# A change to a kernel

A Trainium2 kernel in raw Bass. Each change is traced through the code before it is run; then its result is given, and at the end why.

## The inputs

From the reference program:

~~~python
kernel_name = 'mk_early_fusion_d1_tok_img512_r4_da2184'
~~~

The reference program's inputs, by name, type and shape:

~~~text
x: float32 [16, 3, 224, 224]
txt: float32 [16, 128, 128]
L0_tok_W: float32 [128, 2352]
L0_tok_b: float32 [128]
L0_tok_class_token: float32 [1, 128]
L0_tok_pos_embed: float32 [65, 128]
L0_attn_Wqk: float32 [128, 256]
L0_attn_bqk: float32 [256]
L0_attn_lepe_w: float32 [128, 1, 3]
L0_attn_lepe_b: float32 [128]
L0_ffn_gate_w: float32 [8, 128]
L0_ffn_biases: float32 [8]
L0_ffn_w1: float32 [8, 128, 256]
L0_ffn_w3: float32 [8, 128, 256]
L0_ffn_w2: float32 [8, 256, 128]
L0_ffn_sw1: float32 [128, 256]
L0_ffn_sw3: float32 [128, 256]
L0_ffn_sw2: float32 [256, 128]
~~~

## The kernel

This version passes the check below. Parts that the changes do not touch are left out, as marked.

~~~python
import numpy as np
import concourse.bass as bass
from concourse import mybir
from contextlib import ExitStack
F32 = mybir.dt.float32
F32R = mybir.dt.float32r
BF16 = mybir.dt.bfloat16
I32 = mybir.dt.int32
U32 = mybir.dt.uint32
ALU = mybir.AluOpType
ACT = mybir.ActivationFunctionType
AX = mybir.AxisListType
P = 128
B, CH, IMG, GRID = 16, 3, 224, 8
PATCH = IMG // GRID
IN_D = CH * PATCH * PATCH
KB = IN_D // P
KR = IN_D - KB * P
D = 128
NP_, NT = GRID * GRID, 128
SEQ = 1 + NP_ + NT
NTOK = B * SEQ
H, HD = 8, 16
G = B // 2
LN_EPS, Z_EPS = 1e-5, 1e-6
E, HID = 8, 256
J = 3 * G + 1
CLS = J - 1
NID = J * P
CAP = 3328
TILES = (2 * NTOK - E) // P + E
# ... lines 32 to 45 left out
C_IOTA = C_ONES + E
C_HALF = C_IOTA + TILES
C_SPLIT = C_HALF + 6
C_VALID = C_SPLIT + 4
NCONST = C_VALID + 1
# ... lines 51 to 59 left out
    for half, at in enumerate((1 + np.arange(P) // 2, 1 + NP_ + np.arange(P))):
# ... lines 61 to 78 left out
def build(nc, patches, txt, w_tok, cls, pos, wqk, bqk, small, gate_b,
# ... lines 80 to 83 left out
    with ctx:
# ... lines 85 to 88 left out
        def sem(name):
            return ctx.enter_context(nc.semaphore(name))
        def sems(name, n):
            return [sem(f"{name}{i}") for i in range(n)]
        cst = sb("cst", [P, NCONST])
# ... lines 94 to 101 left out
        wqk_sb = sb("wqk_sb", [P, 2 * D])
# ... lines 103 to 106 left out
        bq = sb("bq", [4, 2 * D], BF16)
        gateb_sb = sb("gateb_sb", [P, E])
        tri_b = sb("tri_b", [P, P], BF16)
        ones_b = sb("ones_b", [P, P], BF16)
        base_b = sb("base_b", [1, 4, E], BF16)
        cosx = sb("cosx", [P, 3, 2 * D])
        sinx = sb("sinx", [P, 3, 2 * D])
        w13 = sb("w13", [P, E, 2 * HID])
        w2_sb = sb("w2_sb", [P, E, 2, D])
        sw13 = sb("sw13", [P, 2 * HID])
        sw2_sb = sb("sw2_sb", [P, 2, D])
# ... lines 118 to 120 left out
        hrow = sb("hrow", [P, J, D])
        st1, st2 = sb("st1", [P, J, 6]), sb("st2", [P, J, 6])
        mv1, mv2 = sb("mv1", [P, J, 2]), sb("mv2", [P, J, 2])
        lv1, lv2 = sb("lv1", [P, J]), sb("lv2", [P, J])
        rs1, rs2 = sb("rs1", [P, J]), sb("rs2", [P, J])
        nm1, nm2 = sb("nm1", [P, J]), sb("nm2", [P, J])
        xrow = [sb(f"xrow{i}", [P, 3, D]) for i in range(2)]
        xm = [sb(f"xm{i}", [P, 2, D]) for i in range(2)]
        xT = [sb(f"xT{i}", [P, 2 * SEQ]) for i in range(2)]
        att = sb("att", [P, 5, 3, 2 * D])
        ex, ft, cc, ss, rr = (att[:, i, :, :] for i in range(5))
        qq = sb("qq", [P, 2, SEQ, 2])
# ... lines 133 to 136 left out
        zl, zr = sb("zl", [P, 2 * SEQ]), sb("zr", [P, 2 * SEQ])
        ot = sb("ot", [P, 2 * SEQ])
        hl = [sb(f"hl{i}", [P, 2 * SEQ]) for i in range(2)]
# ... lines 140 to 145 left out
        kc = sb("kc", [P, 1])
        kv_c = sb("kv_c", [P, D])
        bank = [pb(f"bank{i}") for i in range(8)]
        GATE_AT, PLACE_AT, TOTAL_AT = 400, 440, 480
# ... lines 150 to 179 left out
        sh_s = [sb(f"sh_s{m}", [P, 3 * P]) for m in range(2)]
        sh_h = [sb(f"sh_h{m}", [P, 3 * P]) for m in range(2)]
# ... lines 182 to 192 left out
        YC = 6
        CHUNKS = [(a, min(a + YC, J)) for a in range(0, J, YC)]
# ... lines 195 to 201 stand in the diff
        cls_dve, cls_act, cls_pe = sem("cls_dve"), sem("cls_act"), sem("cls_pe")
        C_STAT, C_NM, C_FT, C_KVC = 1, 2, 3, 4
        C_LV, C_RS, C_ROW, C_COL, C_EX, C_SET = 1, 2, 3, 6, 7, 10
        C_ROWT, C_QK, C_QKT, C_KV = 1, 2, 3, 4
# ... lines 206 to 215 stand in the diff
        den_done, num_done, zl_done, zr_done, ot_done = (
            sem(n) for n in ("den_done", "num_done", "zl_done", "zr_done", "ot_done"))
        lc_done, tap_done, hl_done, s_done = sem("lc_done"), sem("tap_done"), sem("hl_done"), sem("s_done")
        sr_done, h2_done = sem("sr_done"), sem("h2_done")
        bs2, st2_done, lv2_done, rs2_done, nm2_done, x2_done = (
            sem(n) for n in ("bs2", "st2_done", "lv2_done", "rs2_done", "nm2_done", "x2_done"))
# ... lines 222 to 226 left out
        sh_up, sh_act, sh_mul, sh_down, sh_add = (
            sem(n) for n in ("sh_up", "sh_act", "sh_mul", "sh_down", "sh_add"))
# ... lines 229 to 237 left out
        def after(eng, s, value):
            if not isinstance(value, int) or value > 0:
                eng.wait_ge(s, value)
        def tiles_of(g):
            return list(range(3 * g, 3 * g + 3)) + ([CLS] if g == G - 1 else [])
        def rows_of(j):
# ... lines 244 to 253 stand in the diff
        def slot(u, back):
            return (u - back) % SLOTS
# ... lines 256 to 273 left out
        def out_views(c):
# ... lines 275 to 281 left out
            return views + [(o[1:1 + NP_, :, g, :], hrow[:, 3 * g, :]) for g in range(g0, g1)]
        @block.sync
        def _(sp):
# ... lines 285 to 305 stand in the diff
            for e in range(E):
                row = sp.value_load(tab_p[0:1, e:e + 1], min_val=0, max_val=E * CAP - P)
                sp.dma_start(xs_dram[bass.ds(row, P), :], pad[:]).then_inc(padded, 16)
            sp.wait_ge(scattered, 16 * 2 * J)
            sp.wait_ge(padded, 16 * (E + 1))
# ... lines 311 to 326 left out
            for c, (a, b) in enumerate(CHUNKS):
                rows = rows_of(a)
# ... lines 329 to 338 left out
        def _(act):
            A = nc.scalar.activation
            act.dma_start(cls_in[:, 0, :], cls[:, :].broadcast_to([B, D])).then_inc(s_cls, 16)
            act.dma_start(cls_in[:, 1, :], pos[0:1, :].broadcast_to([B, D])).then_inc(s_cls, 16)
            act.dma_start(cst[:], consts[:, :]).then_inc(s_cst, 16)
            act.dma_start(wqk_sb[:], wqk[:, :]).then_inc(s_wqk, 16)
            act.dma_start(bq_in[:], bqk[:, :].broadcast_to([4, 2 * D])).then_inc(s_bq, 16)
            act.dma_start(posb[:], pos[1:1 + P, :]).then_inc(s_pos, 16)
            act.dma_start(hrow[:, 1:3, :], txt[0:2].rearrange("b t d -> t b d")).then_inc(txt_loaded[0], 16)
            act.dma_start(cols[:], small[:, :]).then_inc(s_cols, 16)
# ... lines 349 to 359 stand in the diff
                nc.scalar.copy(x2T[:, 3 * P * g:3 * P * g + 3 * P], bank[6][:, 0:3 * P]).then_inc(x2T_done, 1)
            def columns1(g):
                act.wait_ge(xt_turned, g + 1)
                after(act, hl_done, g - 1)
                nc.scalar.copy(xT[g % 2][:, 2:2 * SEQ], bank[2][:, 0:2 * (SEQ - 1)]).then_inc(xT_done, 1)
            def scores(g):
# ... lines 366 to 375 stand in the diff
                act.wait_ge(xT_done, g + 1)
                after(act, s_done, g - 1)
                A(hl[g % 2][:], xT[g % 2][:], ACT.Identity, bias=cols[:, 3:4], scale=cols[:, 1:2]).then_inc(lc_done, 1)
            def queries(g):
                act.wait_ge(qT_done, g + 1)
                after(act, num_done, g)
# ... lines 382 to 411 stand in the diff
            def norm2(g):
                act.wait_ge(nm2_done, g + 1)
                for j in range(3 * g, 3 * g + 3):
                    last = A(xd[:, j, :, 0:D], hrow[:, j, :].rearrange("p (o d) -> p o d", o=1).broadcast_to([P, 2, D]),
                             ACT.Identity, bias=nm2[:, j:j + 1], scale=rs2[:, j:j + 1])
                last.then_inc(x2_done, 1)
# ... lines 418 to 422 left out
            A(xcls[:], hrow[0:B, CLS, :], ACT.Identity, bias=nm1[0:B, CLS:J], scale=rs1[0:B, CLS:J]).then_inc(cls_act, 1)
            act.wait_ge(cls_pe, C_ROWT)
            nc.scalar.copy(xclsT[:], bank[6][:, 0:B]).then_inc(cls_act, 1)
            for i in range(2):
                nc.scalar.copy(xT[i][:, 0:2], bank[6][:, 0:2]).then_inc(cls_act, 1)
            act.wait_ge(cls_pe, C_QK)
            A(ex_c[:], bank[1][0:B, 0:2 * D], ACT.Exp, bias=-1.0).then_inc(cls_act, 1)
            act.wait_ge(cls_pe, C_QKT)
            for i in range(2):
# ... lines 432 to 471 stand in the diff
                last = A(lv2[0:rows, at], mv2[0:rows, at, 1], ACT.Ln, bias=LN_EPS)
            last.then_inc(lv2_done, 1)
            act.wait_ge(lv2_done, G)
            for rows, at in last_tiles:
# ... lines 476 to 507 stand in the diff
                at, q = slot(u, 0), u % 2
                act.wait_ge(up_done[at], turns(n, u, 0))
                after(act, hm_done[slot(u, 2)], turns(n, u, 2))
                A(hs[q][:], bank[2 + q][:, 0:HID], ACT.Silu).then_inc(silu_done[at], 1)
# ... lines 512 to 537 left out
            for c, (a, b) in enumerate(CHUNKS):
                rows = rows_of(a)
# ... lines 540 to 548 left out
        def _(pool):
# ... lines 550 to 566 left out
            for g in range(G):
# ... lines 568 to 571 left out
                for j in tiles_of(g):
                    rows = rows_of(j)
# ... lines 574 to 592 left out
        def _(dve):
# ... lines 594 to 599 left out
            def tile_stats(st, mv, tiles, s, seen):
                for j in tiles:
                    V.bn_stats(st[0:rows_of(j), j, :], hrow[0:rows_of(j), j, :]).then_inc(s, 1)
                seen[0] += len(tiles)
                dve.wait_ge(s, seen[0])
                for j in tiles:
                    last = V.bn_aggr(mv[0:rows_of(j), j, :], st[0:rows_of(j), j, :])
                return last
            seen1, seen2 = [0], [0]
            def less_mean(nm, mv, rs, rows, at):
# ... lines 610 to 617 stand in the diff
            def patch_stats(g):
                dve.wait_ge(hp_done, g + 1)
# ... lines 620 to 664 stand in the diff
            def attended(g):
                dve.wait_ge(zr_done, g + 1)
                dve.wait_ge(num_done, g + 1)
                V.tensor_tensor(ot[:], bank[4][:, 0:2 * SEQ], zr[:], ALU.mult).then_inc(ot_done, 1)
# ... lines 669 to 680 left out
            def choices(g):
# ... lines 682 to 700 left out
                first = 0 if g > 0 else 1
# ... lines 702 to 733 left out
            V.scalar_tensor_tensor(out=bq[:], in0=bq_h[:, 2, :], scalar=split[:, 2:3], in1=bq_sel[:, 1, :],
                                   op0=ALU.mult, op1=ALU.add).then_inc(bq_done, 1)
            V.tensor_copy(tri_b[:], cst[:, C_TRI:C_TRI + P]).then_inc(small_set, 1)
# ... lines 737 to 742 stand in the diff
            dve.wait_ge(s_pos, 16)
            patch_rows(0)
            patch_stats(0)
# ... lines 746 to 751 stand in the diff
            dve.wait_ge(cls_dve, C_KVC)
# ... lines 753 to 790 stand in the diff
                    V.tensor_tensor(hrow[:, 3 * c:3 * c + 3, :], bank[3][:, 0:3 * D].rearrange("p (t d) -> p t d", t=3),
                                    hrow[:, 3 * c:3 * c + 3, :], ALU.add).then_inc(sh_add, 1)
                else:
                    V.tensor_tensor(hrow[0:B, CLS, :], bank[3][0:B, 0:D], hrow[0:B, CLS, :], ALU.add).then_inc(sh_add, 1)
            def remainder_w13(e):
# ... lines 796 to 804 stand in the diff
            dve.wait_ge(h2_done, G + 1)
            tile_stats(st2, mv2, [CLS], bs2, seen2).then_inc(st2_done, 1)
            positions(G - 2)
            dve.wait_ge(rs2_done, G)
            dve.wait_ge(st2_done, G + 1)
# ... lines 810 to 813 left out
            for j in tiles_of(G - 1):
                rows = rows_of(j)
# ... lines 816 to 831 stand in the diff
            def every_tile(ap):
                return ap.rearrange("p (o e) -> p o e", o=1).broadcast_to([P, TILES, E])
            iota = cst[:, C_IOTA:C_IOTA + TILES]
# ... lines 835 to 838 left out
            then(V.tensor_tensor_scan(te[:], cst[:, C_ONES:C_ONES + E], tf[:], 0.0, ALU.mult, ALU.add))
# ... lines 840 to 846 stand in the diff
            then(V.tensor_scalar(t_r[:, 0, :], t_e[:], float(CAP), None, ALU.mult))
            then(V.scalar_tensor_tensor(out=t_r[:, 1, :], in0=t_s[:], scalar=float(P), in1=t_r[:, 0, :],
                                        op0=ALU.mult, op1=ALU.add))
# ... lines 850 to 853 left out
            then(V.tensor_tensor(tn[:], n_e[:], cst[:, C_BASE:C_BASE + E], ALU.add))
            V.tensor_copy(tab_p[:], tn[:]).then_inc(tab_done, 1)
            shared_add(4)
# ... lines 857 to 875 stand in the diff
            dve.reg_mov(sent_reg, 0)
# ... lines 877 to 914 left out
            for c, (a, b) in enumerate(CHUNKS):
                rows = rows_of(a)
# ... lines 917 to 924 left out
                V.tensor_tensor(hrow[0:rows, a:b, :], hrow[0:rows, a:b, :], y_rows[0:rows, 1, a:b, :], ALU.add
                                ).then_inc(fin_done, 1)
# ... lines 927 to 934 stand in the diff
                for k in range(first, min(end, KB)):
                    if g == 0 and k in FIRST_AT:
                        pe.wait_ge(first_loaded[FIRST_AT[k]], 32)
                    M(bank[7][:, 0:D], xp[p][:, k, :], wt[:, k, :], start=(k == 0), stop=False)
                if end > KB:
                    if g == 0:
                        pe.wait_ge(s_wtok, 32)
# ... lines 942 to 962 stand in the diff
                T(bank[3][:, 0:P], s_all[:, g, 2:2 + P], ident)
# ... lines 964 to 969 left out
            def feature_rows(ps, src):
                T(ps[:, 0:P], src[:, 0, 0:D], ident)
# ... lines 972 to 991 stand in the diff
                             start=False, stop=(b == 1))
                last.then_inc(kv_done, 1)
            def attend(g):
# ... lines 995 to 1000 stand in the diff
                pe.wait_ge(qrc_done, g + 1)
                for b in range(2):
                    last = M(of_batch(bank[4][:, 0:2 * SEQ], b), kvm[:, b, :], qq[:, 1, :, b], start=True, stop=True)
                last.then_inc(num_done, 1)
            def turn_second(g):
                pe.wait_ge(x2_done, g + 1)
                after(pe, pr_done, g)
                for t, j in enumerate(tiles_of(g)):
                    rows = rows_of(j)
                    last = T(bank[6][:, P * t:P * t + rows], xd[0:rows, j, 0, 0:D], ident[0:rows, 0:rows])
                last.then_inc(x2_turned, 1)
            def gate(g):
                pe.wait_ge(x2T_done, g + 1)
                for t, j in enumerate(tiles_of(g)):
                    rows = rows_of(j)
                    last = M(bank[6][0:rows, GATE_AT + E * t:GATE_AT + E * t + E], x2T[:, P * j:P * j + rows], gate_sb,
                             start=True, stop=True)
                last.then_inc(gate_done, 1)
            def place(g):
                n = len(tiles_of(g))
                pe.wait_ge(both_done, g + 1)
                ps = bank[6][:, PLACE_AT:PLACE_AT + n * E]
# ... lines 1023 to 1029 left out
                if g == G - 1:
                    last = M(bank[6][:, TOTAL_AT:TOTAL_AT + E], ones_b[:], total[:], start=True, stop=True)
                last.then_inc(place_done, 1)
# ... lines 1033 to 1046 stand in the diff
            last.then_inc(cls_pe, 1)
# ... lines 1048 to 1079 stand in the diff
            def shared_down(c):
                n = shared_cols(c)[1]
                after(pe, sh_add, c)
                if c == 0:
                    pe.wait_ge(h2_done, G + 1)
                pe.wait_ge(sh_mul, 2 * c + 2)
                for t in range(max(n // P, 1)):
                    rows = min(n, P)
                    for m in range(2):
# ... lines 1089 to 1110 stand in the diff
            shared_down(SH - 1)
            pe.wait_ge(sh_add, SH)
# ... lines 1113 to 1132 left out
            def up(n, u):
                at, q = slot(u, 2), u % 2
                first = expert_at(u, 2)
# ... lines 1136 to 1147 left out
            def down(n, u):
                at, q = slot(u, 4), u % 2
                w = w2_sb[:].rearrange("p e k d -> p (e k d)")
                first = expert_at(u, 4)
# ... lines 1152 to 1205 left out
~~~

## The check

Each version is built for the chip and then run in the instruction-level simulator with its race detector on. The run must end, and the outputs must be finite and agree with the reference within bounds. A version can fail by a data race, a semaphore race, a deadlock, NaN or inf, wrong values, a read of memory that it has not written, or a refusal by the build. The simulator fills memory that was never written with NaN and refuses most reads of bytes that still belong to an earlier tile. The race detector takes semaphore waits and drains, with what follows from them, as order. Queue order serves between TensorE's matmuls and transposes, except in the row-tile case below; on another engine it does not order a compute instruction's write after an earlier compute instruction's read, whatever the distance. It also counts as data races, when nothing orders them, two engines on one PSUM bank and 32-partition quadrant, reads included; two matmuls from different row tiles of one tiling mode into one bank and quadrant; and two Pool instructions in which different Q7 cores both read or both write the same 16 partitions, the cores being counted from each operand's start partition. A wait on an engine's compute instruction covers its earlier compute instructions. Most reads of SBUF or PSUM bytes last written under another tensor's name are refused, padding included.

## Change 1, to the kernel above

~~~diff
--- before.py
+++ after.py
@@ -195,7 +195,7 @@
         first_loaded = sems("first_loaded", len(FIRST))
         s_cst, s_wtok, s_cls, s_pos, s_wqk, s_bq, s_cols, s_ids, s_wexp = (
             sem(n) for n in ("s_cst", "s_wtok", "s_cls", "s_pos", "s_wqk", "s_bq", "s_cols", "s_ids", "s_wexp"))
-        x_loaded, txt_loaded = sems("x_loaded", 2), sems("txt_loaded", G)
+        x_loaded, txt_loaded = sems("x_loaded", 2), sems("txt_loaded", 3)
         ones_set, turns_set, pad_set, ids_ready = sem("ones_set"), sem("turns_set"), sem("pad_set"), sem("ids_ready")
         chain = sem("chain")
         small_set, bq_done = sem("small_set"), sem("bq_done")
@@ -206,10 +206,12 @@
         tok_done, hp_done = sem("tok_done"), sem("hp_done")
         bs1, st1_done, lv1_done, rs1_done, nm1_done, xrow_done = (
             sem(n) for n in ("bs1", "st1_done", "lv1_done", "rs1_done", "nm1_done", "xrow_done"))
+        stx_done, lvx_done, rsx_done, nmx_done, xtext_done = (
+            sem(n) for n in ("stx_done", "lvx_done", "rsx_done", "nmx_done", "xtext_done"))
         xm_done, xt_turned, xT_done = sem("xm_done"), sem("xt_turned"), sem("xT_done")
         qka_done, qkb_done, exa_done, exb_done, fta_done, ftb_done = (
             sem(n) for n in ("qka_done", "qkb_done", "exa_done", "exb_done", "fta_done", "ftb_done"))
-        cs_done, rr_done = sem("cs_done"), sem("rr_done")
+        cs_done, rr_done, ks_done = sem("cs_done"), sem("rr_done"), sem("ks_done")
         qT_done, qrT_done, qc_done, qrc_done = sem("qT_done"), sem("qrT_done"), sem("qc_done"), sem("qrc_done")
         kv_done, kst_done, kvt_done, kvm_done, ksm_done = (
             sem(n) for n in ("kv_done", "kst_done", "kvt_done", "kvm_done", "ksm_done"))
@@ -244,10 +246,12 @@
             return B if j == CLS else P
         def text_cols(ap, at, b):
             return ap[:, at:at + 2 * NT].rearrange("p (t b) -> p t b", b=2)[:, :, b]
+        def texts_of(ap, first, end):
+            return ap[:, 3 * first:3 * end].rearrange("p (g t) -> p g t", t=3)[:, :, 1:3]
         def of_batch(ap, b):
             return ap.rearrange("p (t b) -> p t b", b=2)[:, :, b]
         def up_banks(c, m):
-            return [(0, 1), (4, 5), (2, 7)][(2 * c + m) % 3]
+            return [(0, 1), (2, 7), (4, 5)][(2 * c + m) % 3]
         SH = G + 1
         def shared_cols(c):
             return (384 * c, 384) if c < G else (CLS * P, B)
@@ -285,21 +289,30 @@
             w_of_block = w_tok[0:KB * P, :].rearrange("(q k) h -> q k h", k=KB)
             def patches_of(g):
                 return patches[g * IN_D:g * IN_D + KB * P, :].rearrange("(q k) t -> q k t", k=KB)
-            def load_text(g):
-                sp.dma_start(hrow[:, 3 * g + 1:3 * g + 3, :], txt[2 * g:2 * g + 2].rearrange("b t d -> t b d")
-                             ).then_inc(txt_loaded[g], 16)
             for i, (a, b) in enumerate(FIRST):
                 sp.dma_start(wt[:, a:b, :], w_of_block[:, a:b, :]).then_inc(first_loaded[i], 16)
                 sp.dma_start(xp[0][:, a:b, :], patches_of(0)[:, a:b, :]).then_inc(first_loaded[i], 16)
             sp.dma_start(wt_rest[:], w_tok[KB * P:IN_D + 1, :]).then_inc(s_wtok, 16)
             sp.wait_ge(ones_set, 2)
             sp.dma_start(xr[0][0:KR, :], patches[KB * P:IN_D, :]).then_inc(s_wtok, 16)
+            sp.dma_start(hrow[:, 4:6, :], txt[2:4].rearrange("b t d -> t b d")).then_inc(txt_loaded[1], 16)
             for g in range(1, G):
                 p = g % 2
                 after(sp, tok_done, g - 1)
                 sp.dma_start(xp[p], patches_of(g)).then_inc(x_loaded[p], 16)
                 sp.dma_start(xr[p][0:KR, :], patches[g * IN_D + KB * P:(g + 1) * IN_D, :]).then_inc(x_loaded[p], 16)
-                load_text(g)
+                if g == 1:
+                    texts = txt[4:B].rearrange("(g b) t d -> t g b d", b=2)
+                    rows = hrow[:, 6:CLS, :].rearrange("p (g t) d -> p g t d", t=3)
+                    for b in range(2):
+                        sp.dma_start(rows[:, :, 1 + b, :], texts[:, :, b, :]).then_inc(txt_loaded[2], 16)
+                if g == 2:
+                    sp.dma_start(sw13[:, 0:HID], sw1[:, :]).then_inc(s_wexp, 16)
+                    sp.dma_start(sw13[:, HID:2 * HID], sw3[:, :]).then_inc(s_wexp, 16)
+                    sp.dma_start(sw2_sb[:], sw2.rearrange("(k q) d -> q k d", q=P)).then_inc(s_wexp, 16)
+                    sp.dma_start(w13[:, :, 0:HID], w1.rearrange("e d h -> d e h")).then_inc(s_wexp, 16)
+                    sp.dma_start(w13[:, :, HID:2 * HID], w3.rearrange("e d h -> d e h")).then_inc(s_wexp, 16)
+                    sp.dma_start(w2_sb[:], w2.rearrange("e (k q) d -> q e k d", q=P)).then_inc(s_wexp, 16)
             sp.wait_ge(pad_set, 2)
             sp.dma_start(xs_dram[E * CAP:, :], pad[:]).then_inc(padded, 16)
             sp.wait_ge(tab_done, 1)
@@ -349,11 +362,12 @@
             act.dma_start(gateb_sb[:], gate_b[:, :].broadcast_to([P, E])).then_inc(s_cols, 16)
             act.dma_start(dest_sb[:], dests[:, :]).then_inc(s_ids, 16)
             act.preload_act_table_set("natural_log_exp_and_others")
+            def inverse_log(g):
+                act.wait_ge(den_done, g + 1)
+                A(zl[:], bank[5][:, 0:2 * SEQ], ACT.Ln, bias=Z_EPS).then_inc(zl_done, 1)
             def inverse(g):
-                act.wait_ge(den_done, g + 1)
+                act.wait_ge(zl_done, g + 1)
                 after(act, ot_done, g)
-                A(zl[:], bank[5][:, 0:2 * SEQ], ACT.Ln, bias=Z_EPS).then_inc(zl_done, 1)
-                act.wait_ge(zl_done, g + 1)
                 A(zr[:], zl[:], ACT.Exp, scale=-1.0).then_inc(zr_done, 1)
             def columns2(g):
                 act.wait_ge(x2_turned, g + 1)
@@ -366,10 +380,11 @@
                 act.wait_ge(gate_done, g + 1)
                 nc.scalar.copy(sc[:, 3 * g:3 * g + 3, :], bank[6][:, GATE_AT:GATE_AT + 3 * E].rearrange(
                     "p (j e) -> p j e", e=E)).then_inc(sc_done, 1)
-            def exps(g):
+            def exps_most(g):
                 act.wait_ge(qka_done, g + 1)
                 after(act, ftb_done, g)
                 A(ex[:, 0:2, :], bank[0][:].rearrange("p (t c) -> p t c", t=2), ACT.Exp, bias=-1.0).then_inc(exa_done, 1)
+            def exps_rest(g):
                 act.wait_ge(qkb_done, g + 1)
                 A(ex[:, 2, :], bank[1][:, 0:2 * D], ACT.Exp, bias=-1.0).then_inc(exb_done, 1)
             def centre_tap(g):
@@ -382,30 +397,45 @@
                 nc.scalar.copy(qq[:, 0, 1:SEQ, :].rearrange("p t b -> p (t b)"), bank[2][:, 0:2 * (SEQ - 1)]).then_inc(qc_done, 1)
             def turned_queries(g):
                 act.wait_ge(qrT_done, g + 1)
+                after(act, num_done, g)
                 nc.scalar.copy(qq[:, 1, 1:SEQ, :].rearrange("p t b -> p (t b)"), bank[3][:, 0:2 * (SEQ - 1)]).then_inc(qrc_done, 1)
-            def rstd(g, st_done, mv, lv, rs, lv_done, rs_done):
-                act.wait_ge(st_done, g + 1)
+            def rstd1(g):
+                act.wait_ge(st1_done, g + 1)
+                at = slice(3 * g, 3 * g + 1)
+                A(lv1[:, at], mv1[:, at, 1], ACT.Ln, bias=LN_EPS).then_inc(lv1_done, 1)
+                act.wait_ge(lv1_done, g + 1)
+                A(rs1[:, at], lv1[:, at], ACT.Exp, scale=-0.5).then_inc(rs1_done, 1)
+            def rstd_texts(turn, first, end):
+                act.wait_ge(stx_done, end)
+                A(texts_of(lv1, first, end), texts_of(mv1[:, :, 1], first, end), ACT.Ln, bias=LN_EPS).then_inc(lvx_done, 1)
+                act.wait_ge(lvx_done, turn)
+                A(texts_of(rs1, first, end), texts_of(lv1, first, end), ACT.Exp, scale=-0.5).then_inc(rsx_done, 1)
+            def rstd2(g):
+                act.wait_ge(st2_done, g + 1)
                 at = slice(3 * g, 3 * g + 3)
-                A(lv[:, at], mv[:, at, 1], ACT.Ln, bias=LN_EPS).then_inc(lv_done, 1)
-                act.wait_ge(lv_done, g + 1)
-                A(rs[:, at], lv[:, at], ACT.Exp, scale=-0.5).then_inc(rs_done, 1)
-            def rstd1(g):
-                rstd(g, st1_done, mv1, lv1, rs1, lv1_done, rs1_done)
-            def rstd2(g):
-                rstd(g, st2_done, mv2, lv2, rs2, lv2_done, rs2_done)
+                A(lv2[:, at], mv2[:, at, 1], ACT.Ln, bias=LN_EPS).then_inc(lv2_done, 1)
+                act.wait_ge(lv2_done, g + 1)
+                A(rs2[:, at], lv2[:, at], ACT.Exp, scale=-0.5).then_inc(rs2_done, 1)
             def key_sums(g):
                 act.wait_ge(kst_done, g + 1)
                 for b in range(2):
                     last = A(ksm[:, b, :], mask, ACT.Copy, scale=kst[:, b:b + 1])
                 last.then_inc(ksm_done, 1)
-            def norm1(g):
+            def row1(g, t):
+                j = 3 * g + t
+                return A(xrow[g % 2][:, t, :], hrow[:, j, :], ACT.Identity, bias=nm1[:, j:j + 1], scale=rs1[:, j:j + 1])
+            def norm_texts(g):
+                act.wait_ge(nmx_done, min(g, 2) + 1)
+                after(act, kv_done, g - 1)
+                row1(g, 1)
+                row1(g, 2).then_inc(xtext_done, 1)
+            def norm_patches(g):
                 act.wait_ge(nm1_done, g + 1)
                 after(act, kv_done, g - 1)
-                for t in range(3):
-                    j = 3 * g + t
-                    last = A(xrow[g % 2][:, t, :], hrow[:, j, :], ACT.Identity, bias=nm1[:, j:j + 1], scale=rs1[:, j:j + 1])
-                last.then_inc(xrow_done, 1)
+                row1(g, 0).then_inc(xrow_done, 1)
+            def by_turns(g):
                 act.wait_ge(xrow_done, g + 1)
+                after(act, kv_done, g - 1)
                 for b in range(2):
                     last = A(xm[g % 2][:, b, :], xrow[g % 2][:, 0, :], ACT.Copy, scale=cst[:, C_HALF + b:C_HALF + b + 1])
                 last.then_inc(xm_done, 1)
@@ -432,40 +462,51 @@
                 nc.scalar.copy(qq[:, i, 0, :], bank[6][:, 32:34]).then_inc(cls_act, 1)
             nc.scalar.copy(kc[:], bank[6][:, 64:65]).then_inc(cls_act, 1)
             act.wait_ge(s_cols, 32)
-            rstd1(0)
-            norm1(0)
-            act.dma_start(sw13[:, 0:HID], sw1[:, :]).then_inc(s_wexp, 16)
-            act.dma_start(sw13[:, HID:2 * HID], sw3[:, :]).then_inc(s_wexp, 16)
-            act.dma_start(sw2_sb[:], sw2.rearrange("(k q) d -> q k d", q=P)).then_inc(s_wexp, 16)
-            act.dma_start(w13[:, :, 0:HID], w1.rearrange("e d h -> d e h")).then_inc(s_wexp, 16)
-            act.dma_start(w13[:, :, HID:2 * HID], w3.rearrange("e d h -> d e h")).then_inc(s_wexp, 16)
-            act.dma_start(w2_sb[:], w2.rearrange("e (k q) d -> q e k d", q=P)).then_inc(s_wexp, 16)
-            for i in range(G):
+            for i in range(-1, G):
                 if i >= 1:
                     inverse(i - 1)
-                if i >= 2:
-                    columns2(i - 2)
-                columns1(i)
-                if i >= 2:
-                    scores(i - 2)
-                exps(i)
-                centre_tap(i)
-                queries(i)
+                if i >= 0:
+                    exps_most(i)
+                    by_turns(i)
+                    exps_rest(i)
+                    centre_tap(i)
                 if i >= 1:
                     rstd2(i - 1)
-                turned_queries(i)
+                if i + 1 < G:
+                    if i < 2:
+                        rstd_texts(i + 2, i + 1, G if i == 1 else i + 2)
+                    norm_texts(i + 1)
+                if i >= 1:
+                    norm2(i - 1)
+                if i >= 0:
+                    queries(i)
+                if i >= 1:
+                    columns2(i - 1)
                 if i + 1 < G:
                     rstd1(i + 1)
-                key_sums(i)
+                    norm_patches(i + 1)
+                if i >= 0:
+                    key_sums(i)
                 if i >= 1:
-                    norm2(i - 1)
+                    scores(i - 1)
+                if i >= 0:
+                    turned_queries(i)
                 if i + 1 < G:
-                    norm1(i + 1)
+                    columns1(i + 1)
+                if i >= 0:
+                    inverse_log(i)
+            def shared_silu(c, m):
+                n = shared_cols(c)[1]
+                act.wait_ge(sh_up, 2 * c + m + 1)
+                after(act, sh_mul, 2 * c - 1 + m)
+                A(sh_s[m][:, 0:n], bank[up_banks(c, m)[0]][:, 0:n], ACT.Silu).then_inc(sh_act, 1)
             inverse(G - 1)
+            act.preload_act_table(ACT.Silu)
             act.wait_ge(s_done, G)
             nc.scalar.copy(s_col[:].rearrange("p (g b) -> p g b", b=2), s_all[:, :, 0:2]).then_inc(s_done, 1)
-            columns2(G - 2)
-            scores(G - 2)
+            shared_silu(0, 0)
+            shared_silu(0, 1)
+            act.preload_act_table_set("natural_log_exp_and_others")
             act.wait_ge(st2_done, G + 1)
             last_tiles = [(P, slice(3 * (G - 1), CLS)), (B, slice(CLS, J))]
             for rows, at in last_tiles:
@@ -476,32 +517,26 @@
                 last = A(rs2[0:rows, at], lv2[0:rows, at], ACT.Exp, scale=-0.5)
             last.then_inc(rs2_done, 1)
             act.preload_act_table(ACT.Silu)
-            def shared_silu(c):
-                n = shared_cols(c)[1]
-                for m in range(2):
-                    act.wait_ge(sh_up, 2 * c + m + 1)
-                    after(act, sh_mul, 2 * c - 1 + m)
-                    A(sh_s[m][:, 0:n], bank[up_banks(c, m)[0]][:, 0:n], ACT.Silu).then_inc(sh_act, 1)
             def round_w13(e):
                 part = slice(e * 2 * HID, (e + 1) * 2 * HID)
                 nc.scalar.copy(w13_h[:, part], w13_flat[:, part]).then_inc(wh_done, 1)
             act.wait_ge(s_wexp, 96)
-            shared_silu(0)
+            shared_silu(1, 0)
             act.wait_ge(x2_turned, G)
             nc.scalar.copy(x2T[:, 3 * P * (G - 1):3 * P * (G - 1) + 3 * P + B], bank[6][:, 0:3 * P + B]).then_inc(x2T_done, 1)
             for j in tiles_of(G - 1):
                 rows = rows_of(j)
                 nc.scalar.copy(xd[0:rows, j, 1, 0:D], xd[0:rows, j, 0, 0:D]).then_inc(twice_done, 1)
-            shared_silu(1)
+            shared_silu(1, 1)
             act.wait_ge(gate_done, G)
             nc.scalar.copy(sc[:, 3 * (G - 1):CLS, :], bank[6][:, GATE_AT:GATE_AT + 3 * E].rearrange("p (j e) -> p j e", e=E))
             nc.scalar.copy(sc[0:B, CLS, :], bank[6][0:B, GATE_AT + 3 * E:GATE_AT + 4 * E]).then_inc(sc_done, 1)
-            shared_silu(2)
-            round_w13(0)
-            for c in range(3, SH):
-                shared_silu(c)
-                for e in range(c - 2, E if c == SH - 1 else c - 1):
-                    round_w13(e)
+            for c in range(2, SH):
+                shared_silu(c, 0)
+                shared_silu(c, 1)
+                if c >= 3:
+                    for e in range(2 * (c - 3), min(2 * (c - 2), E)):
+                        round_w13(e)
             sent_reg = act.alloc_register("sent")
             act.reg_mov(sent_reg, 0)
             def gate(n, u):
@@ -610,8 +645,12 @@
                 return V.scalar_tensor_tensor(out=nm[0:rows, at], in0=mv[0:rows, at, 0], scalar=-1.0, in1=rs[0:rows, at],
                                               op0=ALU.mult, op1=ALU.mult)
             def text_stats(g):
-                dve.wait_ge(txt_loaded[g], 16)
-                tile_stats(st1, mv1, [3 * g + 1, 3 * g + 2], bs1, seen1)
+                dve.wait_ge(txt_loaded[min(g, 2)], 32 if g >= 2 else 16)
+                tile_stats(st1, mv1, [3 * g + 1, 3 * g + 2], bs1, seen1).then_inc(stx_done, 1)
+            def mean_texts(turn, first, end):
+                dve.wait_ge(rsx_done, turn)
+                V.scalar_tensor_tensor(out=texts_of(nm1, first, end), in0=texts_of(mv1[:, :, 0], first, end), scalar=-1.0,
+                                       in1=texts_of(rs1, first, end), op0=ALU.mult, op1=ALU.mult).then_inc(nmx_done, 1)
             def patch_rows(g):
                 dve.wait_ge(tok_done, g + 1)
                 V.tensor_tensor(hrow[:, 3 * g, :], bank[7][:, 0:D], posb[:], ALU.mult).then_inc(hp_done, 1)
@@ -620,45 +659,49 @@
                 tile_stats(st1, mv1, [3 * g], bs1, seen1).then_inc(st1_done, 1)
             def mean1(g):
                 dve.wait_ge(rs1_done, g + 1)
-                less_mean(nm1, mv1, rs1, P, slice(3 * g, 3 * g + 3)).then_inc(nm1_done, 1)
+                less_mean(nm1, mv1, rs1, P, slice(3 * g, 3 * g + 1)).then_inc(nm1_done, 1)
             def mean2(g):
                 dve.wait_ge(rs2_done, g + 1)
                 less_mean(nm2, mv2, rs2, P, slice(3 * g, 3 * g + 3)).then_inc(nm2_done, 1)
-            def elu(g):
+            def elu_most(g):
                 dve.wait_ge(exa_done, g + 1)
-                after(dve, kv_done, g)
+                after(dve, ks_done, g)
                 V.scalar_tensor_tensor(out=ft[:, 0:2, :], in0=ex[:, 0:2, :], scalar=1.0,
                                        in1=bank[0][:].rearrange("p (t c) -> p t c", t=2),
                                        op0=ALU.min, op1=ALU.max).then_inc(fta_done, 1)
+            def elu_rest(g):
                 dve.wait_ge(exb_done, g + 1)
                 V.scalar_tensor_tensor(out=ft[:, 2, :], in0=ex[:, 2, :], scalar=1.0, in1=bank[1][:, 0:2 * D],
                                        op0=ALU.min, op1=ALU.max).then_inc(ftb_done, 1)
             def turn_parts(g):
                 dve.wait_ge(fta_done, g + 1)
                 dve.wait_ge(ftb_done, g + 1)
-                V.tensor_tensor(cc[:], ft[:], cosx[:], ALU.mult)
                 f = ft[:].rearrange("p t (h a e) -> p (t h) a e", a=2, e=HD // 2)
                 V.tensor_tensor(ss[:].rearrange("p t (h a e) -> p (t h) a e", a=2, e=HD // 2), f[:, :, ::-1, :],
-                                sinx[:].rearrange("p t (h a e) -> p (t h) a e", a=2, e=HD // 2), ALU.mult
-                                ).then_inc(cs_done, 1)
+                                sinx[:].rearrange("p t (h a e) -> p (t h) a e", a=2, e=HD // 2), ALU.mult)
+                V.tensor_tensor(cc[:], ft[:], cosx[:], ALU.mult).then_inc(cs_done, 1)
             def turn(g):
                 dve.wait_ge(cs_done, g + 1)
+                after(dve, kv_done, g)
+                after(dve, qrT_done, g)
                 V.tensor_tensor(rr[:], cc[:], ss[:], ALU.add).then_inc(rr_done, 1)
             def heads(g):
                 dve.wait_ge(kv_done, g + 1)
                 after(dve, num_done, g)
+                after(dve, ksm_done, g)
                 V.tensor_tensor(kst[:], bank[4][:, 2 * D:2 * D + 2], kc[:].broadcast_to([P, 2]), ALU.add).then_inc(kst_done, 1)
                 V.tensor_tensor(kvt[:], bank[4][:, 0:2 * D].rearrange("p (b c) -> p b c", b=2),
                                 mask.rearrange("p (o c) -> p o c", o=1).broadcast_to([P, 2, D]), ALU.mult).then_inc(kvt_done, 1)
                 dve.wait_ge(kvt_done, g + 1)
                 V.tensor_tensor(kvm[:], kvt[:], kv_c[:].rearrange("p (o c) -> p o c", o=1).broadcast_to([P, 2, D]),
                                 ALU.add).then_inc(kvm_done, 1)
-            def taps(g):
-                x, y = xT[g % 2], hl[g % 2]
+            def tap_before(g):
+                x, y, n = xT[g % 2], hl[g % 2], 2 * (SEQ - 1)
                 dve.wait_ge(lc_done, g + 1)
-                n = 2 * (SEQ - 1)
                 V.scalar_tensor_tensor(out=y[:, 2:2 + n], in0=x[:, 0:n], scalar=cols[:, 0:1], in1=y[:, 2:2 + n],
                                        op0=ALU.mult, op1=ALU.add).then_inc(tap_done, 1)
+            def tap_behind(g):
+                x, y, n = xT[g % 2], hl[g % 2], 2 * (SEQ - 1)
                 dve.wait_ge(tap_done, g + 1)
                 V.scalar_tensor_tensor(out=y[:, 0:n], in0=x[:, 2:2 + n], scalar=cols[:, 2:3], in1=y[:, 0:n],
                                        op0=ALU.mult, op1=ALU.add).then_inc(hl_done, 1)
@@ -737,6 +780,7 @@
             V.tensor_copy(base_b[:], cst[0:1, C_BASE:C_BASE + E].rearrange("p (o e) -> p o e", o=1)
                           .broadcast_to([1, 4, E])).then_inc(small_set, 1)
             text_stats(0)
+            mean_texts(1, 0, 1)
             dve.wait_ge(cls_act, C_EX)
             V.scalar_tensor_tensor(out=ft_c[:], in0=ex_c[:], scalar=1.0, in1=bank[1][0:B, 0:2 * D],
                                    op0=ALU.min, op1=ALU.max).then_inc(cls_dve, 1)
@@ -746,6 +790,7 @@
             dve.wait_ge(cls_pe, C_KV)
             V.tensor_tensor(kv_c[:], bank[5][:, 0:D], mask, ALU.mult).then_inc(cls_dve, 1)
             mean1(0)
+            text_stats(1)
             dve.wait_ge(turns_set, 6)
             dve.wait_ge(s_cols, 32)
             dve.wait_ge(cls_act, C_SET)
@@ -753,38 +798,47 @@
             dve.wait_ge(small_set, 4)
             for i in range(G):
                 if i >= 1:
+                    mean1(i)
+                    heads(i - 1)
+                    tap_behind(i - 1)
+                if i == 1:
+                    for g in range(4, G):
+                        text_stats(g)
+                if i >= 2:
+                    choices(i - 2)
+                if i >= 1:
                     attended(i - 1)
                     mixed(i - 1)
-                if i >= 2:
-                    choices(i - 2)
-                elu(i)
+                elu_most(i)
                 if i >= 1:
                     second_rows(i - 1)
-                turn_parts(i)
-                if i + 1 < G:
-                    text_stats(i + 1)
-                turn(i)
-                if i >= 1:
                     second_stats(i - 1)
-                if i + 1 < G:
-                    patch_rows(i + 1)
-                    patch_stats(i + 1)
+                elu_rest(i)
+                if i == 0:
+                    mean_texts(2, 1, 2)
                 if i >= 2:
                     positions(i - 2)
                 if i >= 1:
                     mean2(i - 1)
-                heads(i)
+                if i == 1:
+                    mean_texts(3, 2, G)
+                turn_parts(i)
                 if i + 1 < G:
-                    mean1(i + 1)
-                taps(i)
-            def shared_mul(c):
+                    patch_rows(i + 1)
+                turn(i)
+                if i + 1 < G:
+                    patch_stats(i + 1)
+                tap_before(i)
+                if i == 0:
+                    text_stats(2)
+                    text_stats(3)
+            def shared_mul(c, m):
                 n = shared_cols(c)[1]
-                for m in range(2):
-                    dve.wait_ge(sh_act, 2 * c + m + 1)
-                    if m == 0:
-                        after(dve, sh_down, c)
-                    V.tensor_tensor(sh_h[m][:, 0:n], sh_s[m][:, 0:n], bank[up_banks(c, m)[1]][:, 0:n], ALU.mult
-                                    ).then_inc(sh_mul, 1)
+                dve.wait_ge(sh_act, 2 * c + m + 1)
+                if m == 0:
+                    after(dve, sh_down, c)
+                V.tensor_tensor(sh_h[m][:, 0:n], sh_s[m][:, 0:n], bank[up_banks(c, m)[1]][:, 0:n], ALU.mult
+                                ).then_inc(sh_mul, 1)
             def shared_add(c):
                 dve.wait_ge(sh_down, c + 1)
                 if c < G:
@@ -796,9 +850,13 @@
                 dve.wait_ge(wh_done, e + 1)
                 part = slice(e * 2 * HID, (e + 1) * 2 * HID)
                 V.tensor_tensor(w13_l[:, part], w13_flat[:, part], w13_h[:, part], ALU.subtract).then_inc(wl_done, 1)
+            heads(G - 1)
+            tap_behind(G - 1)
+            choices(G - 2)
             attended(G - 1)
             mixed(G - 1)
-            choices(G - 2)
+            shared_mul(0, 0)
+            shared_mul(0, 1)
             second_rows(G - 1)
             V.tensor_tensor(hrow[0:B, CLS, :], bank[3][0:B, 3 * D:4 * D], hrow[0:B, CLS, :], ALU.add).then_inc(h2_done, 1)
             second_stats(G - 1)
@@ -816,16 +874,18 @@
                 last = V.tensor_scalar(xd[0:rows, j, 0, 0:D], hrow[0:rows, j, :], rs2[0:rows, j:j + 1], nm2[0:rows, j:j + 1],
                                        ALU.mult, ALU.add)
             last.then_inc(x2_done, 1)
-            shared_mul(0)
             shared_add(0)
-            shared_mul(1)
+            shared_mul(1, 0)
+            shared_mul(1, 1)
             choices(G - 1)
             shared_add(1)
-            shared_mul(2)
+            shared_mul(2, 0)
+            shared_mul(2, 1)
             positions(G - 1)
             V.tensor_copy(n_e[:], bank[6][:, TOTAL_AT:TOTAL_AT + E]).then_inc(total_ready, 1)
             shared_add(2)
-            shared_mul(3)
+            shared_mul(3, 0)
+            shared_mul(3, 1)
             dve.wait_ge(total_ready, 1)
             def per_tile(ap):
                 return ap.rearrange("p (j o) -> p j o", o=1).broadcast_to([P, ap.shape[1], E])
@@ -840,7 +900,8 @@
             then(V.tensor_tensor(ge[:], per_tile(iota), every_tile(te[:]), ALU.is_ge))
             then(V.tensor_reduce(t_e[:], ge[:], AX.X, ALU.add))
             shared_add(3)
-            shared_mul(4)
+            shared_mul(4, 0)
+            shared_mul(4, 1)
             then(V.tensor_tensor(gn[:], ge[:], every_tile(tf[:]), ALU.mult))
             then(V.tensor_reduce(t_s[:], gn[:], AX.X, ALU.add))
             then(V.tensor_tensor(t_s[:], iota, t_s[:], ALU.subtract))
@@ -857,19 +918,20 @@
             def best_score(scores, best):
                 then(V.tensor_reduce(best, scores, AX.X, ALU.max))
             for c in range(5, SH):
-                shared_mul(c)
-                if c == 5:
+                shared_mul(c, 0)
+                shared_mul(c, 1)
+                if c == 6:
                     best_score(sc[:], top[:, 0, :])
                     then(V.tensor_tensor(eq[:], sc[:], per_tile(top[:, 0, :]), ALU.is_equal))
                     then(V.tensor_tensor(wk[:], eq[:], cst[:, C_RANK:C_RANK + E].rearrange("p (o e) -> p o e", o=1)
                                          .broadcast_to([P, J, E]), ALU.mult))
-                if c == 6:
+                if c == 7:
                     then(V.tensor_reduce(rk[:], wk[:], AX.X, ALU.max))
                     then(V.tensor_tensor(pick_u[:], wk[:], per_tile(rk[:]), ALU.is_equal))
                     then(V.scalar_tensor_tensor(out=eq[:], in0=pick_u[:], scalar=-1e30, in1=sc[:],
                                                 op0=ALU.mult, op1=ALU.add))
                     V.tensor_reduce(top[:, 1, :], eq[:], AX.X, ALU.max).then_inc(top_done, 1)
-                for e in range(c - 5, E if c == SH - 1 else c - 4):
+                for e in range(3 * (c - 5), min(3 * (c - 4), E)):
                     remainder_w13(e)
                 shared_add(c)
             sent_reg = dve.alloc_register("sent")
@@ -927,8 +989,9 @@
         @block.tensor
         def _(pe):
             M, T = nc.tensor.matmul, nc.tensor.transpose
-            def tokens(g, first, end):
+            def tokens(g, part):
                 p = g % 2
+                first, end = ((0, 5), (5, 10), (10, 15), (15, KB + 1))[part]
                 if first == 0:
                     after(pe, hp_done, g)
                     after(pe, x_loaded[p], 32 * (g // 2 + p))
@@ -942,21 +1005,21 @@
                     M(bank[7][:, 0:D], xr[p][0:KR + 1, :], wt_rest[:], start=False, stop=True).then_inc(tok_done, 1)
             def turn_rows(g):
                 pe.wait_ge(xrow_done, g + 1)
+                pe.wait_ge(xtext_done, g + 1)
                 after(pe, qc_done, g)
                 feature_rows(bank[2], xrow[g % 2]).then_inc(xt_turned, 1)
-            def project(g):
+            def project_tile(ps, lhs):
+                M(ps, ones_b[0:4, :], bq[:], start=True, stop=False)
+                return M(ps, lhs, wqk_sb[:], start=False, stop=True)
+            def project_most(g):
                 x = xT[g % 2]
                 pe.wait_ge(xT_done, g + 1)
                 after(pe, fta_done, g)
-                for t, ps, lhs in ((0, bank[0][:, 0:2 * D], x[:, 2:2 + P]),
-                                   (1, bank[0][:, 2 * D:4 * D], text_cols(x, 2 + P, 0)),
-                                   (2, bank[1][:, 0:2 * D], text_cols(x, 2 + P, 1))):
-                    if t == 2:
-                        after(pe, ftb_done, g)
-                    M(ps, ones_b[0:4, :], bq[:], start=True, stop=False)
-                    last = M(ps, lhs, wqk_sb[:], start=False, stop=True)
-                    if t > 0:
-                        last.then_inc((qka_done, qkb_done)[t - 1], 1)
+                project_tile(bank[0][:, 0:2 * D], x[:, 2:2 + P])
+                project_tile(bank[0][:, 2 * D:4 * D], text_cols(x, 2 + P, 0)).then_inc(qka_done, 1)
+            def project_rest(g):
+                after(pe, ftb_done, g)
+                project_tile(bank[1][:, 0:2 * D], text_cols(xT[g % 2], 2 + P, 1)).then_inc(qkb_done, 1)
             def mixed_rows(g):
                 pe.wait_ge(s_done, g + 1)
                 pe.wait_ge(qrc_done, g + 1)
@@ -972,20 +1035,23 @@
                 for b in range(2):
                     last = T(text_cols(ps, P, b), src[:, 1 + b, 0:D], ident)
                 return last
-            def sums(g):
+            def turn_queries(g):
                 pe.wait_ge(fta_done, g + 1)
                 pe.wait_ge(ftb_done, g + 1)
                 pe.wait_ge(xT_done, g + 1)
                 feature_rows(bank[2], ft).then_inc(qT_done, 1)
                 after(pe, ot_done, g)
                 for t in range(3):
-                    M(bank[4][:, 2 * D:2 * D + 2], ft[:, t, D:2 * D], cst[:, C_HALF + 2 * t:C_HALF + 2 * t + 2],
-                      start=(t == 0), stop=(t == 2))
-                pe.wait_ge(rr_done, g + 1)
+                    last = M(bank[4][:, 2 * D:2 * D + 2], ft[:, t, D:2 * D], cst[:, C_HALF + 2 * t:C_HALF + 2 * t + 2],
+                             start=(t == 0), stop=(t == 2))
+                last.then_inc(ks_done, 1)
+            def turn_turned(g):
                 after(pe, h2_done, g)
                 feature_rows(bank[3], rr).then_inc(qrT_done, 1)
-                after(pe, zl_done, g)
+            def sums(g):
+                pe.wait_ge(rr_done, g + 1)
                 pe.wait_ge(xm_done, g + 1)
+                after(pe, ot_done, g)
                 M(bank[4][:, 0:2 * D], rr[:, 0, D:2 * D], xm[g % 2][:].rearrange("p b d -> p (b d)"), start=True, stop=False)
                 for b in range(2):
                     last = M(bank[4][:, D * b:D * b + D], rr[:, 1 + b, D:2 * D], xrow[g % 2][:, 1 + b, :],
@@ -995,6 +1061,7 @@
                 pe.wait_ge(qc_done, g + 1)
                 pe.wait_ge(kvm_done, g + 1)
                 pe.wait_ge(ksm_done, g + 1)
+                after(pe, zl_done, g)
                 for b in range(2):
                     last = M(of_batch(bank[5][:, 0:2 * SEQ], b), ksm[:, b, :], qq[:, 0, :, b], start=True, stop=True)
                 last.then_inc(den_done, 1)
@@ -1033,14 +1100,16 @@
             pe.wait_ge(s_cst, 16)
             pe.wait_ge(cls_act, C_ROW)
             T(bank[6][:, 0:B], xcls[:], ident[0:B, 0:B]).then_inc(cls_pe, 1)
-            tokens(0, 0, 9)
+            tokens(0, 0)
+            tokens(0, 1)
             pe.wait_ge(small_set, 2)
             pe.wait_ge(s_wqk, 16)
             pe.wait_ge(bq_done, 1)
             pe.wait_ge(cls_act, C_COL)
             M(bank[1][0:B, 0:2 * D], ones_b[0:4, 0:B], bq[:], start=True, stop=False)
             M(bank[1][0:B, 0:2 * D], xclsT[:], wqk_sb[:], start=False, stop=True).then_inc(cls_pe, 1)
-            tokens(0, 9, KB + 1)
+            tokens(0, 2)
+            tokens(0, 3)
             pe.wait_ge(cls_dve, C_FT)
             for i in range(2):
                 last = T(bank[6][:, 32 * (1 + i):32 * (1 + i) + B], ft_c[:, D * i:D * i + D], ident[0:B, 0:B])
@@ -1048,32 +1117,42 @@
             M(bank[5][:, 0:D], ft_c[0:1, D:2 * D], xcls[0:1, :], start=True, stop=True).then_inc(cls_pe, 1)
             pe.wait_ge(small_set, 4)
             for i in range(G):
-                turn_rows(i)
-                if i + 1 < G:
-                    tokens(i + 1, 0, 5)
+                if i >= 1:
+                    tokens(i, 3)
+                    turn_queries(i - 1)
+                if i >= 2:
+                    turn_second(i - 2)
+                if i >= 1:
+                    sums(i - 1)
+                    turn_turned(i - 1)
                 if i >= 2:
                     gate(i - 2)
-                project(i)
+                turn_rows(i)
+                if i >= 1:
+                    attend(i - 1)
+                project_most(i)
+                if i + 1 < G:
+                    tokens(i + 1, 0)
                 if i >= 1:
                     mixed_rows(i - 1)
+                project_rest(i)
                 if i + 1 < G:
-                    tokens(i + 1, 5, 12)
+                    tokens(i + 1, 1)
                 if i >= 2:
                     place(i - 2)
                 if i + 1 < G:
-                    tokens(i + 1, 12, KB + 1)
-                sums(i)
-                attend(i)
-                if i >= 1:
-                    turn_second(i - 1)
+                    tokens(i + 1, 2)
             def shared_up(c, m):
                 at, n = shared_cols(c)
                 first, second = up_banks(c, m)
                 after(pe, sh_mul, 2 * c + m - 2)
+                if c == 0 and m == 0:
+                    pe.wait_ge(ftb_done, G)
                 if c == 0 and m == 1:
+                    pe.wait_ge(hp_done, G)
+                    pe.wait_ge(qc_done, G)
+                if c == 1 and m == 0:
                     pe.wait_ge(ot_done, G)
-                if c == 1 and m == 0:
-                    pe.wait_ge(hp_done, G)
                 x = x2T[:, at:at + n]
                 M(bank[second][:, 0:n], sw13[:, HID + P * m:HID + P * m + P], x, start=True, stop=True)
                 M(bank[first][:, 0:n], sw13[:, P * m:P * m + P], x, start=True, stop=True).then_inc(sh_up, 1)
@@ -1089,22 +1168,30 @@
                         last = M(bank[3][0:rows, D * t:D * t + D], sh_h[m][:, P * t:P * t + rows], sw2_sb[:, m, :],
                                  start=(m == 0), stop=(m == 1))
                 last.then_inc(sh_down, 1)
-            gate(G - 2)
+            turn_queries(G - 1)
             pe.wait_ge(s_wexp, 96)
             shared_up(0, 0)
+            turn_second(G - 2)
+            sums(G - 1)
+            turn_turned(G - 1)
+            gate(G - 2)
+            attend(G - 1)
+            shared_up(0, 1)
+            shared_up(1, 0)
             mixed_rows(G - 1)
-            shared_up(0, 1)
             place(G - 2)
-            shared_up(1, 0)
-            turn_second(G - 1)
             shared_down(0)
             shared_up(1, 1)
+            shared_up(2, 0)
+            turn_second(G - 1)
+            shared_up(2, 1)
             gate(G - 1)
-            shared_up(2, 0)
             shared_down(1)
-            shared_up(2, 1)
+            shared_up(3, 0)
             place(G - 1)
-            for c in range(3, SH):
+            shared_down(2)
+            shared_up(3, 1)
+            for c in range(4, SH):
                 shared_up(c, 0)
                 shared_down(c - 1)
                 shared_up(c, 1)
~~~

### Trace

1. The diff in order.
- Semaphores: `txt_loaded` shrinks to 3; `stx_done`, `lvx_done`, `rsx_done`, `nmx_done`, `xtext_done`, `ks_done` are new.
- Helpers: `texts_of` is added; `up_banks` swaps (4,5) with (2,7).
- SP: text loads are regrouped into `hrow[:, 4:6]` and `hrow[:, 6:CLS]`; six expert-weight loads move here at g == 2.
- ACT: `inverse`, `exps`, `rstd1`, `norm1` are split; `rstd_texts` and `norm_texts` added; the loop starts at -1; the shared SiLU is split by m.
- DVE: `text_stats` counts `stx_done`; `mean_texts` is new; `mean1` covers one tile; `elu`, `taps`, `shared_mul` are split; a call `mean_texts(1, 0, 1)` enters the prologue; loop and tail are reordered.
- PE: `tokens` is by parts; `project` and `sums` are split; loop and tail are reordered over banks 0 to 7.

2. Text loads. CLS = 3*8 = 24, so `hrow[:, 6:CLS, :]` has 18 tiles, viewed as 6 groups of 3. `txt[4:B]` has 12 batches, viewed as 6 by 2. Each of two DMAs moves [128, 6, 128] into tile 1 or 2 of each group. Both add 16 to `txt_loaded[2]`, and `text_stats` waits for 32, the full sum. Group 1 has its own DMA and a wait of 16. Group 0 stays on ACT. This matches the Trainium skill page on DMA, which says that only the full count shows that all data landed.

3. Expert loads. They add 6*16 = 96 to `s_wexp`, equal to both waits of 96. SP reaches them after `tok_done` 1. The consumers come after the main loop, so these counts close.

4. `texts_of`. For first 2, end 8 it takes columns 6:24, folds them to 6 by 3 and keeps 1:3. On `mv1[:, :, 1]` the stride of 2 merely scales. The partition dimension stays dim 0. Input and output shapes agree at [128, 6, 2].

5. Text turns in the loop. ACT calls `rstd_texts(i + 2, i + 1, ...)` for i = -1, 0, 1: turn 1 on group 0, turn 2 on group 1, turn 3 on groups 2 to 7. DVE has matching calls `mean_texts(1, 0, 1)`, `(2, 1, 2)`, `(3, 2, G)`. Turn 3 waits for `stx_done` 8; DVE issues text_stats 0 and 1 in the prologue, 2 and 3 at i = 0, 4 to 7 at i = 1 before its own `mean_texts(3, 2, G)`. The counts balance. Where turn 1 sits relative to the class-token handshake remains to be seen.

6. The DVE prologue in order:
 `text_stats(0)`
 `mean_texts(1, 0, 1)`, which begins `dve.wait_ge(rsx_done, turn)` with turn 1
 `dve.wait_ge(cls_act, C_EX)`
 `V.scalar_tensor_tensor(out=ft_c[:], ...).then_inc(cls_dve, 1)`, the increment that makes `cls_dve` reach C_FT = 3.
So no `ft_c` is made until `rsx_done` is 1.

7. Who raises `rsx_done`? Only `rstd_texts`: `A(texts_of(rs1, ...), ... ACT.Exp, scale=-0.5).then_inc(rsx_done, 1)`. The name is new with this diff, and its sole call is inside `for i in range(-1, G)`. Can ACT reach that loop first? Before it, ACT executes:
 `act.wait_ge(cls_pe, C_QK)`, then the Exp to `ex_c`
 `act.wait_ge(cls_pe, C_QKT)` with C_QKT = 3
 copies of the column-0 queries and of `kc`
 `act.wait_ge(s_cols, 32)`, then the loop.
So ACT needs `cls_pe` at 3.

8. Who raises `cls_pe` to 3? PE adds 1 after the transpose of `xcls` and 1 after the projection to bank 1. The third comes after
 `pe.wait_ge(cls_dve, C_FT)`
and `last = T(bank[6][:, 32 * (1 + i):...], ft_c[:, ...], ...)` with `last.then_inc(cls_pe, 1)`. PE therefore waits for `cls_dve` 3, and the transposes read `ft_c`, which DVE has not produced.

9. Could some other increment open the ring? `cls_dve` 1 and 2 are C_STAT and C_NM, which precede the class normalisation on ACT; C_FT is the `ft_c` operation printed behind `mean_texts`. In the version before, DVE went from `text_stats(0)` straight to the wait on C_EX, so nothing on DVE waited for ACT's later work. There, C_EX = 7 was reachable: C_LV, C_RS, C_ROW = 3, two text copies after xclsT to 6, then Exp 7. ACT now still reaches 7, but then stops for C_QKT. The sequencers run in program order, so ACT cannot run the loop's `rstd_texts` past its wait, and DVE cannot issue `ft_c` past its wait.
The ring is: DVE waits `rsx_done` 1 <- ACT loop i = -1 <- `cls_pe` 3 <- PE <- `cls_dve` 3 <- DVE. It holds on every schedule.

10. Remaining places, briefly. `up_banks`: call (0,0) takes banks 0, 1 after `ftb_done` G, (0,1) takes 2, 7 after `hp_done` and `qc_done` G, and (1,0) takes 4, 5 after `ot_done` G. The last covers bank 5, since `ot_done` follows `zr_done`, which follows `zl_done`. `sums` writes bank 4 after `ot_done` g; `turn_turned` writes bank 3 after `h2_done` g; `attend` writes bank 5 after `zl_done` g.

11. New reuse guards: `rr` is rewritten after `kv_done` and `qrT_done` g; `ft` after `ks_done` g, which in PE order also follows the transposes of `ft`. `kst` is rewritten after `ksm_done` g. `xrow` waits for `kv_done` g - 1, the last reader of the same parity. These look sound, but the execution never gets to the second group.

12. Is anything met before the ring? The prologue DMAs write distinct places, and `stx_done` 1 is raised by DVE itself. No race or unwritten read shows in the printed prologue before the stop. PE can finish `tokens(0, 2)` and `tokens(0, 3)`, then stops at C_FT. SP stops later on tokens that never complete. The simulator should therefore end with ACT, DVE and PE waiting on one another. The forecast is a deadlock, certain from the prologue order, ahead of any possible fault in the loop.

Verdict before the run: it deadlocks (chance of passing: 3 in 100).

### Result

The version deadlocked.

~~~text
DeadlockException: Deadlock detected!
simulate(): machine quiescent with 18 timeline(s) still parked — deadlock:
  Core 0: DVE waits for ACT, ACT waits for PE, PE waits for DVE.
  The program has branches, so an instruction said to be still to come may never run.
  Core 0: DVE is stuck at I-1512 (TensorScalarPtr, kernel.py:652): rsx_done (Sem138) is 0 and must be >= 1. ACT I-570 (Activation, kernel.py:412) would add 1, but comes 5 instructions after I-563, where ACT is stuck; 2 more instructions would add to it.
  Core 0: ACT is stuck at I-563 (TensorCopy, kernel.py:462):
~~~

## Trying a fix

Steps 6 to 9 found this ring. DVE's I-1512 is `mean_texts(1, 0, 1)` at `rsx_done` 0; ACT's I-563 at line 462 stands before I-570. The message is cut there. The call must follow `ft_c` yet precede `mean1(0)`, since `rstd1(0)` follows `norm_texts(0)`.

~~~diff
--- before.py
+++ after.py
@@ -781,5 +781,4 @@
                           .broadcast_to([1, 4, E])).then_inc(small_set, 1)
             text_stats(0)
-            mean_texts(1, 0, 1)
             dve.wait_ge(cls_act, C_EX)
             V.scalar_tensor_tensor(out=ft_c[:], in0=ex_c[:], scalar=1.0, in1=bank[1][0:B, 0:2 * D],
@@ -790,4 +789,5 @@
             dve.wait_ge(cls_pe, C_KV)
             V.tensor_tensor(kv_c[:], bank[5][:, 0:D], mask, ALU.mult).then_inc(cls_dve, 1)
+            mean_texts(1, 0, 1)
             mean1(0)
             text_stats(1)
~~~

DVE now issues `ft_c`, the patch statistics and `kv_c` before it waits for `rsx_done` 1. PE can raise `cls_pe` to C_QKT and C_KV, ACT can enter its loop, and `nmx_done` 1 precedes the wait for `rs1_done` 1. No count changes. The loop and tail have not run yet; their printed waits close on recounting, but a race resting on left-out lines could still show. Chance of passing: 85 in 100.

The patched version passed the check.

The run confirms that issuing `mean_texts(1, 0, 1)` behind `kv_c` opens the ring and that the loop and tail pass in the simulator; the patched version was not run on a chip. It cures the fault: every wait stays. The text means of group 0 no longer precede the class and patch work. "must follow `ft_c`" holds only while ACT waits for C_QKT before its loop; moving that wait, with the copies behind it, behind `norm_texts(0)` is another place to mend.

## Why change 1 failed

The deciding rule, from the code, is that each engine passes its waits in program order, so an increment behind a wait does not come while that wait is parked. Before the change nothing on DVE ahead of `ft_c` waited for ACT's work behind C_QKT. A chip would hang too, because each engine has its own instruction stream and the semaphore waits cannot be satisfied; the Trainium skill page on debugging hangs lists an unsatisfiable set of waits as a cause.

The trace in hindsight. Steps 6 to 9 decided it. One slip is in step 9: "two text copies after xclsT to 6". Those copies write the class column from `bank[6][:, 0:2]` into `xT[0]` and `xT[1]`, not text; `cls_act` goes 3, then 4 with `xclsT`, then 5 and 6, and 7 with the Exp, so the total stands. The first result says nothing of the loop guards in steps 10 and 11, but the patched version keeps those lines and passed the simulator check.

To carry over. When a change adds a wait to an engine or moves one, find the instruction that brings that semaphore to the awaited count and list every wait in front of it on its own engine. Then check that none of those depends, directly or through other engines, on work issued after the new wait.
